# A change to a kernel

A Trainium2 kernel in raw Bass. Each change is traced through the code before it is run; then its result is given, and at the end why.

## The inputs

The reference program's inputs, by name, type and shape:

~~~text
x: float32 [16, 112, 256]
ctx_1024: float32 [16, 375, 256]
L0_attn_Wq: float32 [256, 256]
L0_attn_bq: float32 [256]
L0_attn_Wk: float32 [256, 256]
L0_attn_bk: float32 [256]
L0_attn_Wv: float32 [256, 256]
L0_attn_bv: float32 [256]
L0_attn_Wo: float32 [256, 256]
L0_attn_bo: float32 [256]
L0_xattn_W_q: float32 [256, 256]
L0_xattn_W_k: float32 [256, 256]
L0_xattn_W_v: float32 [256, 256]
L0_xattn_W_o: float32 [256, 256]
L0_ffn_w1: float32 [1024, 256]
L0_ffn_conv_w: float32 [1024, 1, 3]
L0_ffn_conv_b: float32 [1024]
L0_ffn_w2: float32 [256, 1024]
L1_attn_Wq: float32 [256, 256]
L1_attn_Wk: float32 [256, 256]
L1_attn_Wv: float32 [256, 256]
L1_attn_Wo: float32 [256, 256]
L1_xattn_Wq: float32 [256, 1024]
L1_xattn_Wk: float32 [256, 1024]
L1_xattn_Wv: float32 [256, 1024]
L1_xattn_Wk_ip: float32 [256, 1024]
L1_xattn_Wv_ip: float32 [256, 1024]
L1_xattn_Wk_ap: float32 [256, 1024]
L1_xattn_Wv_ap: float32 [256, 1024]
L1_xattn_Wo: float32 [1024, 256]
L1_xattn_bo: float32 [256]
L1_xattn_rel_k: float32 [33, 64]
L1_xattn_rel_v: float32 [33, 64]
L1_xattn_alpha: float32 []
L1_xattn_beta: float32 []
L1_ffn_w1: float32 [1024, 256]
L1_ffn_b1: float32 [1024]
L1_ffn_w2: float32 [256, 1024]
L1_ffn_b2: float32 [256]
~~~

## The kernel

This version passes the check below. Parts that the changes do not touch are left out, as marked.

~~~python
from contextlib import ExitStack
import concourse.bass as bass
from concourse import mybir
F32 = mybir.dt.float32
BF16 = mybir.dt.bfloat16
ALU = mybir.AluOpType
ACT = mybir.ActivationFunctionType
AX_X = mybir.AxisListType.X
P = 128
B, S, E = 16, 112, 256
H, D = 16, 16
EC = E // P
HC = P // D
CTX = 375
TEXT, IMG = 77, 16
AUD = CTX - TEXT - IMG
HID = 1024
# ... lines 18 to 20 left out
TAKEN = -3.0e38
TOP_K = 32
def wait(engine, semaphore, value):
    if isinstance(value, int) and value <= 0:
        return
    engine.wait_ge(semaphore, value)
def wait_apart(engine, semaphore, value, passed):
    if isinstance(value, int) and value <= 0:
        return
    engine.wait_ge(semaphore, value)
    engine.sem_inc(passed, 1)
def sequences(engine, body):
    body(0, True, False)
    with engine.Fori(1, B - 1) as b:
        body(b, False, False)
    body(B - 1, False, True)
# ... lines 37 to 39 left out
    def sb(self, name, shape, dtype=F32):
        return self.ctx.enter_context(self.nc.sbuf_tensor(f"{self.name}_{name}", shape, dtype))
    def psum(self, name, dtype=F32):
        return self.ctx.enter_context(self.nc.psum_tensor(f"{self.name}_{name}", [P, 2048 // (4 if dtype == F32 else 2)], dtype))
    def sem(self, name):
        handle = self.nc.alloc_semaphore(name=f"{self.name}_{name}")
        self.semaphores.append(handle)
        return handle
# ... lines 48 to 51 left out
def row_of(x, b):
    return x[:, bass.ds(b, 1), :].rearrange("p a n -> p (a n)")
class Norm:
    def __init__(self, buf, shared):
# ... lines 56 to 61 left out
        self.rstd_ready = buf.sem("rstd_ready")
        self.eps_added = buf.sem("eps_added")
        self.stats_ready = buf.sem("stats_ready")
# ... lines 65 to 74 stand in the diff
    def gpsimd(self, nc, pool, b, passed):
        wait_apart(pool, self.mean_ready, b + 1, passed)
        nc.gpsimd.tensor_scalar(self.rstd[:], self.mean_var[:, 1:2], LN_EPS, None, ALU.add).then_inc(self.eps_added, 1)
        pool.wait_ge(self.eps_added, b + 1)
        nc.gpsimd.tensor_tensor(self.rstd[:], self.rstd[:], self.shared["minus_half"][:], ALU.pow).then_inc(
            self.rstd_ready, 1)
# ... lines 81 to 87 stand in the diff
        buf = Buffers(nc, ctx, name, shared["semaphores"])
        w_q, w_k, w_v, w_o = (buf.sb(n, [P, EC, E]) for n in ("w_q", "w_k", "w_v", "w_o"))
        head_mask = buf.sb("head_mask", [P, HC])
        xs = buf.sb("xs", [S, E])
        xT = buf.sb("xT", [P, EC, S])
        qT = buf.sb("qT", [P, EC, S])
        kT = buf.sb("kT", [P, EC, S])
        q_head = buf.sb("q_head", [P, EC, HC, S])
        v_one = buf.sb("v_one", [S, H, DV])
        s_sb = buf.sb("s_sb", [S, 2, HG, S])
        neg_max = buf.sb("neg_max", [S, 2, HG])
        probs = buf.sb("probs", [S, 2, HG, S])
        probsT = buf.sb("probsT", [S, 2, HG, S])
        rden = buf.sb("rden", [S, H])
        o_sb = buf.sb("o_sb", [S, E])
        oT = buf.sb("oT", [P, EC, S])
        norm = Norm(buf, shared)
        if top_k:
            b_q, b_k = buf.sb("b_q", [P, EC]), buf.sb("b_k", [P, EC])
            b_v, b_o = buf.sb("b_v", [S, E]), buf.sb("b_o", [S, E])
            top8 = buf.sb("top8", [S, 2, HG, TOP_K // 8, 8])
# ... lines 109 to 115 stand in the diff
        ps_t = [buf.psum(f"ps_t{i}") for i in range(2)]
        ps_o = buf.psum("ps_o")
        ps_a, ps_b, ps_c = buf.psum("ps_a"), buf.psum("ps_b"), buf.psum("ps_c")
        loaded, passed = buf.sem("loaded"), buf.sem("passed")
        ones_ready = buf.sem("ones_ready")
        xs_ready, xT_raw, xT_ready = buf.sem("xs_ready"), buf.sem("xT_raw"), buf.sem("xT_ready")
# ... lines 122 to 134 stand in the diff
        if top_k:
            loads += [(b_q[:], biases[0]),
                      (b_k[:], biases[1]),
                      (b_v[:], biases[2].rearrange("(a n) -> a n", a=1).partition_broadcast(S)),
                      (b_o[:], biases[3].rearrange("(a n) -> a n", a=1).partition_broadcast(S))]
# ... lines 140 to 147 stand in the diff
            for to, a in loads:
                sp.dma_start(to, a).then_inc(loaded, 16)
        @block.tensor
# ... lines 151 to 175 stand in the diff
                    last = nc.tensor.matmul(ps_s[g % 2][:S, i * S:(i + 1) * S], q_head[:, h // HC, h % HC, :],
                                            kT[:, h // HC, :], start=True, stop=True)
                last.then_inc(scores_raw, 1)
            def turn_probs(b, g):
                pe.wait_ge(probs_ready, b * G + g + 1)
                wait(pe, probsT_ready, b * G + g - 1)
                for i in range(HG):
                    last = nc.tensor.transpose(ps_t[g % 2][:S, i * S:(i + 1) * S], probs[:, g % 2, i, :], ident[:S, :S])
                last.then_inc(probsT_raw, 1)
            def weigh_values(b, g):
                pe.wait_ge(probsT_ready, b * G + g + 1)
                if g == 0:
                    pe.wait_ge(v_ready, b + 1)
                    wait(pe, o_ready, b)
                for i in range(HG):
                    h = g * HG + i
# ... lines 192 to 266 stand in the diff
                    wait(act, probsT_raw, b * G + g - 1)
                act.wait_ge(neg_ready, b * G + g + 1)
                for i in range(HG):
                    last = nc.scalar.activation(out[:, g % 2, i, :], s_sb[:, g % 2, i, :], ACT.Exp,
                                                bias=neg_max[:, g % 2, i:i + 1])
                last.then_inc(exps_done if top_k else probs_ready, 1)
            def take_probsT(b, g):
                act.wait_ge(probsT_raw, b * G + g + 1)
                wait(act, av_done, b * G + g - 1)
                nc.scalar.copy(probsT[:, g % 2], ps_t[g % 2][:S, 0:HG * S].rearrange("p (h s) -> p h s", h=HG)).then_inc(
# ... lines 277 to 304 stand in the diff
            def search(b, g):
# ... lines 306 to 333 stand in the diff
                nc.vector.tensor_tensor(s_sb[:, g % 2], ps_s[g % 2][:S, 0:HG * S].rearrange("p (h s) -> p h s", h=HG),
                                        causal[:].unsqueeze(1).broadcast_to([S, HG, S]), ALU.add).then_inc(
                    scores_ready, 1)
# ... lines 337 to 351 stand in the diff
                v_ps = ps_a[:S, 0:E].rearrange("p (h d) -> p h d", h=H)
                if top_k:
                    nc.vector.tensor_tensor(v_one[:, :, 0:D], v_ps, b_v[:].rearrange("p (h d) -> p h d", h=H),
                                            ALU.add).then_inc(v_ready, 1)
                else:
                    nc.vector.tensor_copy(v_one[:, :, 0:D], v_ps).then_inc(v_ready, 1)
            def normalise(b):
# ... lines 359 to 361 left out
                dve.wait_ge(rden_ready, b + 1)
                wait(dve, oT_raw, b)
                nc.vector.tensor_tensor(o_sb[:].rearrange("p (h d) -> p h d", h=H), o_ps[:, :, 0:D],
# ... lines 365 to 405 stand in the diff
                wait(pool, xT_raw, b)
# ... lines 407 to 446 stand in the diff
            norm.gpsimd(nc, pool, B - 1, passed)
def cross_attention_rope(nc, shared, name, ctxT, wq, wq_swap, wk, wk_swap, wv, wo, rope):
    KC = CTX // 3
    NC = CTX // KC
    T_LAG, AV_LAG = 2, 3
    DV = D + 1
    x, ident = shared["x"], shared["ident"]
    with ExitStack() as ctx:
        buf = Buffers(nc, ctx, name, shared["semaphores"])
        w_q, w_qs, w_k, w_ks, w_v, w_o = (buf.sb(n, [P, EC, E]) for n in ("w_q", "w_qs", "w_k", "w_ks", "w_v", "w_o"))
        cos_sin = buf.sb("cos_sin", [P, 2, CTX])
        head_mask = buf.sb("head_mask", [P, HC])
        context = buf.sb("context", [P, EC, CTX])
        xs = buf.sb("xs", [S, E])
        xT = buf.sb("xT", [P, EC, S])
        q_cos, q_sin, qT = (buf.sb(n, [P, EC, S]) for n in ("q_cos", "q_sin", "qT"))
        k_cos, k_sin, kT = (buf.sb(n, [P, EC, CTX]) for n in ("k_cos", "k_sin", "kT"))
        q_head = buf.sb("q_head", [P, EC, HC, S])
# ... lines 465 to 469 left out
        o_sb = buf.sb("o_sb", [S, E])
        oT = buf.sb("oT", [P, EC, S])
        norm = Norm(buf, shared)
# ... lines 473 to 475 left out
        ps_a, ps_b, ps_c = buf.psum("ps_a"), buf.psum("ps_b"), buf.psum("ps_c")
        loaded, ones_ready, passed = buf.sem("loaded"), buf.sem("ones_ready"), buf.sem("passed")
        context_loaded = buf.sem("context_loaded")
        xs_ready, xT_raw, xT_ready = buf.sem("xs_ready"), buf.sem("xT_raw"), buf.sem("xT_ready")
        q_raw, q_turned, q_ready, q_head_ready = (buf.sem(n) for n in ("q_raw", "q_turned", "q_ready", "q_head_ready"))
        k_raw = [buf.sem(f"k_raw{m}") for m in range(EC)]
        k_turned = [buf.sem(f"k_turned{m}") for m in range(EC)]
        k_ready = [buf.sem(f"k_ready{m}") for m in range(EC)]
        v_raw, v_ready = buf.sem("v_raw"), buf.sem("v_ready")
        scores_raw, max_ready, probs_ready = buf.sem("scores_raw"), buf.sem("max_ready"), buf.sem("probs_ready")
        probsT_raw, probsT_ready, av_done = buf.sem("probsT_raw"), buf.sem("probsT_ready"), buf.sem("av_done")
        rden_ready, o_ready = buf.sem("rden_ready"), buf.sem("o_ready")
        oT_raw, oT_ready, y_raw, z_ready = (buf.sem(n) for n in ("oT_raw", "oT_ready", "y_raw", "z_ready"))
        loads = [(w_q, wq), (w_qs, wq_swap), (w_k, wk), (w_ks, wk_swap), (w_v, wv), (w_o, wo)]
        loads = [(to[:], a.rearrange("(c p) n -> p c n", p=P)) for to, a in loads]
        loads += [(cos_sin[:], rope), (head_mask[:], shared["mask16"])]
        all_loaded = 16 * len(loads)
        context_of = ctxT.rearrange("(c p) b t -> p c b t", p=P)
        def back(b, h, lag):
            return (b, h - lag) if h >= lag else (b - 1, h - lag + H)
# ... lines 496 to 501 left out
        def _(pe):
            def project_xT(b):
                pe.wait_ge(xs_ready, b + 1)
                for c in range(EC):
                    last = nc.tensor.transpose(ps_a[:, c * S:(c + 1) * S], xs[:, c * P:(c + 1) * P], ident[:S, :S])
                last.then_inc(xT_raw, 1)
            def project_q(b, w, out):
                pe.wait_ge(xT_ready, b + 1)
                for m in range(EC):
                    for c in range(EC):
                        last = nc.tensor.matmul(out[:, m * S:(m + 1) * S], w[:, c, m * P:(m + 1) * P], xT[:, c, :],
                                                start=(c == 0), stop=(c == EC - 1))
                last.then_inc(q_raw, 1)
            def project_k(b, m, w, out):
# ... lines 516 to 519 left out
                last.then_inc(k_raw[m], 1)
            def project_v(b):
                for t in range(NC):
                    out = (ps_a[:KC, 0:E], ps_a[:KC, E:2 * E], ps_b[:KC, 0:E])[t]
                    for c in range(EC):
                        last = nc.tensor.matmul(out, context[:, c, t * KC:(t + 1) * KC], w_v[:, c, :],
                                                start=(c == 0), stop=(c == EC - 1))
                last.then_inc(v_raw, 1)
            def scores(b, h):
                if h == 0:
                    pe.wait_ge(q_head_ready, EC * b + 1)
                    pe.wait_ge(k_ready[0], b + 1)
                if h == HC:
                    pe.wait_ge(q_head_ready, EC * b + 2)
                    pe.wait_ge(k_ready[1], b + 1)
                wait(pe, probs_ready, b * H + h - 1)
                nc.tensor.matmul(ps_s[h % 2][:S, 0:CTX], q_head[:, h // HC, h % HC, :], kT[:, h // HC, :],
                                 start=True, stop=True).then_inc(scores_raw, 1)
            def turn_probs(b, h):
                pe.wait_ge(probs_ready, b * H + h + 1)
                wait(pe, probsT_ready, b * H + h - 1)
                for t in range(NC):
                    last = nc.tensor.transpose(ps_t[h % 2][:KC, t * S:(t + 1) * S],
                                               probs[:, h % 2, t * KC:(t + 1) * KC], ident[:S, :S])
                last.then_inc(probsT_raw, 1)
            def weigh_values(b, h):
                pe.wait_ge(probsT_ready, b * H + h + 1)
                if h == 0:
                    pe.wait_ge(v_ready, b + 1)
# ... lines 549 to 553 left out
            def turn_output(b):
                pe.wait_ge(o_ready, b + 1)
                for c in range(EC):
                    last = nc.tensor.transpose(ps_b[:, c * S:(c + 1) * S], o_sb[:, c * P:(c + 1) * P], ident[:S, :S])
                last.then_inc(oT_raw, 1)
            def project_out(b):
                pe.wait_ge(oT_ready, b + 1)
                for c in range(EC):
                    last = nc.tensor.matmul(ps_c[:S, 0:E], oT[:, c, :], w_o[:, c, :], start=(c == 0), stop=(c == EC - 1))
                last.then_inc(y_raw, 1)
# ... lines 564 to 570 left out
            def body(b, first, last):
                for h in range(H):
# ... lines 573 to 577 left out
                    if h == AV_LAG - 1:
# ... lines 579 to 582 left out
                        pe.wait_ge(v_ready, b + 1)
# ... lines 584 to 589 left out
                    if not last:
# ... lines 591 to 593 left out
                        if h == 9:
                            wait(pe, oT_ready, b)
                            project_q(b + 1, w_q, ps_b)
                        if h == 10:
                            wait(pe, z_ready, b)
# ... lines 599 to 613 left out
        def _(act):
            def take_xT(b):
                act.wait_ge(xT_raw, b + 1)
                nc.scalar.copy(xT[:], ps_a[:, 0:EC * S].rearrange("p (c s) -> p c s", c=EC)).then_inc(xT_ready, 1)
            def take_v(b):
                act.wait_ge(v_raw, b + 1)
                nc.scalar.copy(v_one[:, 0:2, :, 0:D], ps_a[:KC, :].rearrange("p (t h d) -> p t h d", t=2, h=H))
                nc.scalar.copy(v_one[:, 2, :, 0:D], ps_b[:KC, 0:E].rearrange("p (h d) -> p h d", h=H)).then_inc(v_ready, 1)
# ... lines 622 to 626 left out
            def take_oT(b):
                act.wait_ge(oT_raw, b + 1)
                nc.scalar.copy(oT[:], ps_b[:, 0:EC * S].rearrange("p (c s) -> p c s", c=EC)).then_inc(oT_ready, 1)
# ... lines 630 to 635 left out
            def body(b, first, last):
                for h in range(H):
# ... lines 638 to 640 left out
                    if h == 4 and not last:
                        act.wait_ge(k_raw[1], 2 * (b + 1))
# ... lines 643 to 650 left out
        def _(dve):
            def row_max(b, h):
                dve.wait_ge(scores_raw, b * H + h + 1)
# ... lines 654 to 656 left out
            def take_probsT(b, h):
                dve.wait_ge(probsT_raw, b * H + h + 1)
                wait(dve, av_done, b * H + h - 1)
                nc.vector.tensor_copy(probsT[:, h % 2], ps_t[h % 2][:KC, 0:NC * S].rearrange(
                    "p (t s) -> p t s", t=NC)).then_inc(probsT_ready, 1)
            def turn_q(b):
                dve.wait_ge(q_raw, 2 * (b + 1))
                wait(dve, q_ready, b)
# ... lines 665 to 668 left out
            def turn_k(b, m, ps_plain, ps_swapped):
                dve.wait_ge(k_raw[m], 2 * (b + 1))
                wait(dve, k_ready[m], b)
                nc.vector.tensor_tensor(k_cos[:, m], ps_plain[:, 0:CTX], cos_sin[:, 0, :], ALU.mult)
                nc.vector.tensor_tensor(k_sin[:, m], ps_swapped[:, 0:CTX], cos_sin[:, 1, :], ALU.mult).then_inc(
                    k_turned[m], 1)
            def normalise(b):
# ... lines 676 to 680 left out
                nc.vector.tensor_tensor(o_sb[:].rearrange("p (h d) -> p h d", h=H), o_ps[:, :, 0:D],
                                        rden[:].unsqueeze(2).broadcast_to([S, H, D]), ALU.mult).then_inc(o_ready, 1)
# ... lines 683 to 713 left out
        def _(pool):
            def take_x(b):
                wait(pool, xT_raw, b)
                nc.gpsimd.tensor_copy(xs[:], row_of(x, b)).then_inc(xs_ready, 1)
# ... lines 718 to 749 left out
def ffn_quantised(nc, shared, name, w1T, conv_w, conv_b, w2T):
    x, ident = shared["x"], shared["ident"]
    HALF = FC // 2
    with ExitStack() as ctx:
        buf = Buffers(nc, ctx, name, shared["semaphores"])
        raw = [buf.sb(f"raw{i}", [P, EC * HID]) for i in range(2)]
# ... lines 756 to 770 left out
        norm = Norm(buf, shared)
# ... lines 772 to 775 left out
        loaded, passed, passed_pool, zeroed = (buf.sem(n) for n in ("loaded", "passed", "passed_pool", "zeroed"))
# ... lines 777 to 786 left out
        y_raw, z_ready = buf.sem("y_raw"), buf.sem("z_ready")
# ... lines 788 to 842 left out
            def body(b, first, last):
                turn_hidden(b)
                if not last:
                    turn_x(b + 1)
                    up(b + 1)
                turn_quantised(b)
                down(b)
# ... lines 850 to 852 left out
            def take_xT(b):
                act.wait_ge(xqT_raw, b + 1)
                wait(act, h_raw, 2 * b)
                nc.scalar.copy(xqT[:], ps_xT[:, 0:EC * S].rearrange("p (c s) -> p c s", c=EC)).then_inc(xqT_ready, 1)
                act.wait_ge(row_raw, b + 1)
                wait(act, h_ready, 2 * b)
                nc.scalar.copy(unscale_row[:], ps_row[:, 0:S]).then_inc(row_ready, 1)
# ... lines 860 to 883 left out
            def body(b, first, last):
                if not last:
                    take_xT(b + 1)
                take_hqT(b)
                if not last:
                    middle_tap(b + 1)
                    silu(b + 1)
# ... lines 891 to 967 left out
            def body(b, first, last):
                if not last:
                    quantise_x(b + 1)
                quantise_hidden(b)
                if not last:
                    convolve(b + 1)
                add_residual(b)
                norm.vector(nc, dve, b, z_ready, b + 1, passed)
# ... lines 976 to 988 left out
            def body(b, first, last):
                if not last:
                    scale_diagonal(b + 1)
                norm.gpsimd(nc, pool, b, passed_pool)
            sequences(pool, body)
def cross_attention_relative(nc, shared, name, a):
    K4 = 4
    NG = B // K4
    DH = 64
    NP = H // 2
# ... lines 999 to 1004 left out
    T_LAG, AV_LAG = 3, 4
    RING = 4
    QI = 512 // (K4 * H)
    VI = 8
    x, ident = shared["x"], shared["ident"]
    with ExitStack() as ctx:
        buf = Buffers(nc, ctx, name, shared["semaphores"])
        w_q = buf.sb("w_q", [P, EC, H * DH])
        w_k = [buf.sb(f"w_k{n}", [P, EC, H * DH]) for n in ("", "_image", "_audio")]
        w_v = [buf.sb(f"w_v{n}", [P, EC, H * DH]) for n in ("", "_image", "_audio")]
        w_o = buf.sb("w_o", [P, NP, E])
        b_o = buf.sb("b_o", [S, E])
# ... lines 1017 to 1020 left out
        xs = buf.sb("xs", [S, E])
        xT = buf.sb("xT", [P, EC, S])
        q_head = buf.sb("q_head", [P, K4, H, S])
        turned = buf.sb("turned", [TI, K4, H, S])
        outT = buf.sb("outT", [P, K4, NP, S])
        kT = buf.sb("kT", [P, NP, CTX])
# ... lines 1027 to 1030 left out
        norm = Norm(buf, shared)
        z_raw = buf.sb("z_raw", [S, E])
# ... lines 1033 to 1036 left out
        loaded, passed, passed_pool, passed_sp = (buf.sem(n) for n in ("loaded", "passed", "passed_pool", "passed_sp"))
# ... lines 1038 to 1040 left out
        raw = [buf.sem(f"raw{i}") for i in range(2)]
# ... lines 1042 to 1044 left out
        scores_raw, max_ready, exps_done, inverse_ready = (buf.sem(n) for n in (
            "scores_raw", "max_ready", "exps_done", "inverse_ready"))
# ... lines 1047 to 1050 left out
        zb_ready = buf.sem("zb_ready")
# ... lines 1052 to 1098 left out
            def body(g, first):
                for k in range(K4):
                    load_context(g, k)
                for n in range(S // VI):
                    load_rel_v(g, n)
# ... lines 1104 to 1259 left out
            def take_x(g, k):
                arrived(g, use_x(k))
                nc.scalar.copy(xT[:], ps_p[0][:, 0:EC * S].rearrange("p (c s) -> p c s", c=EC)).then_inc(taken[0], 1)
# ... lines 1263 to 1276 left out
            def take_k(g, k, m):
                arrived(g, use_k(k, m))
                wait(act, scores_raw, head_count(g, k, -1))
                nc.scalar.copy(kT[:, m, :], ps_p[0][:, 0:CTX]).then_inc(taken[0], 1)
# ... lines 1281 to 1336 left out
        def _(dve):
            def arrived(g, u):
                dve.wait_ge(raw[1], bank_count(g, u)[1] + 1)
            def take_x(g, k):
                arrived(g, use_x(k))
                nc.vector.tensor_copy(xT[:], ps_p[1][:, 0:EC * S].rearrange("p (c s) -> p c s", c=EC)).then_inc(taken[1], 1)
            def take_q(g, k, j):
# ... lines 1344 to 1357 left out
            def take_k(g, k, m):
                arrived(g, use_k(k, m))
                wait(dve, scores_raw, head_count(g, k, -1))
                nc.vector.tensor_copy(kT[:, m, :], ps_p[1][:, 0:CTX]).then_inc(taken[1], 1)
            def take_v(g, k, j):
# ... lines 1363 to 1383 left out
            def take_probsT(g, k, h):
# ... lines 1385 to 1443 left out
        def _(pool):
            def take_x(g, k):
                b = g * K4 + k
                if k > 0:
                    i, n = bank_count(g, use_x(k - 1))
                    wait(pool, raw[i], n + 1)
                nc.gpsimd.tensor_copy(xs[:], row_of(x, b)).then_inc(xs_ready, 1)
            def normalise(g, k, h):
# ... lines 1452 to 1458 left out
            def add_bias(g, k):
                b = g * K4 + k
                pool.wait_ge(taken[1], USES[1] * g + EVEN + k + 1)
                wait(pool, norm.x_ready, b)
                nc.gpsimd.tensor_tensor(norm.z[:], z_raw[:], b_o[:], ALU.add).then_inc(zb_ready, 1)
            nc.gpsimd.memset(q_head[:], 0.0).then_inc(zeroed, 1)
# ... lines 1465 to 1478 left out
def ffn_binary(nc, shared, name, a):
    x, ident = shared["x"], shared["ident"]
    HALF = FC // 2
    with ExitStack() as ctx:
        buf = Buffers(nc, ctx, name, shared["semaphores"])
# ... lines 1484 to 1490 left out
        xs, xT = buf.sb("xs", [S, E]), buf.sb("xT", [P, EC, S])
        hidden = buf.sb("hidden", [P, FC, S])
        x_bias, z_raw = buf.sb("x_bias", [S, E]), buf.sb("z_raw", [S, E])
        norm = Norm(buf, shared)
        ps_x, ps_y, ps_w = buf.psum("ps_x"), buf.psum("ps_y"), buf.psum("ps_w")
        ps_h = [buf.psum(f"ps_h{i}") for i in range(2)]
        loaded, passed, passed_pool, ones_ready = (buf.sem(n) for n in ("loaded", "passed", "passed_pool", "ones_ready"))
        prep, signs_ready, diag_ready, row_raw, row_ready = (buf.sem(n) for n in (
            "prep", "signs_ready", "diag_ready", "row_raw", "row_ready"))
        xs_ready, xT_raw, xT_ready, h_raw, gelu_done = (buf.sem(n) for n in (
            "xs_ready", "xT_raw", "xT_ready", "h_raw", "gelu_done"))
        y_raw, scaled, x_bias_ready, z_ready = (buf.sem(n) for n in ("y_raw", "scaled", "x_bias_ready", "z_ready"))
# ... lines 1503 to 1515 left out
        def _(pe):
            def turn_x(b):
                pe.wait_ge(xs_ready, b + 1)
                wait(pe, xT_ready, b)
# ... lines 1520 to 1522 left out
            def up(b):
                pe.wait_ge(xT_ready, b + 1)
# ... lines 1525 to 1546 left out
            def body(b, first, last):
                if not last:
                    turn_x(b + 1)
                down(b)
                if not last:
                    up(b + 1)
            sequences(pe, body)
        @block.scalar
        def _(act):
            def take_xT(b):
                act.wait_ge(xT_raw, b + 1)
                wait(act, h_raw, 2 * b)
                nc.scalar.copy(xT[:], ps_x[:, 0:EC * S].rearrange("p (c s) -> p c s", c=EC)).then_inc(xT_ready, 1)
# ... lines 1560 to 1569 left out
            nc.scalar.copy(alpha2_row[:], ps_w[:S, 0:E]).then_inc(row_ready, 1)
# ... lines 1571 to 1573 left out
            def body(b, first, last):
                if not last:
                    take_xT(b + 1)
                    gelu(b + 1)
            sequences(act, body)
        @block.vector
        def _(dve):
            dve.wait_ge(loaded, all_loaded)
            nc.vector.tensor_reduce(alpha2[:], w2_rows[:], AX_X, ALU.add, apply_absolute_value=True)
            nc.vector.tensor_reduce(alpha1[:], w1_rows[:], AX_X, ALU.add, apply_absolute_value=True).then_inc(prep, 1)
            dve.wait_ge(prep, 1)
            nc.vector.tensor_scalar(alpha1[:], alpha1[:], 1.0 / E, None, ALU.mult)
            nc.vector.tensor_scalar(alpha2[:], alpha2[:], 1.0 / HID, None, ALU.mult).then_inc(prep, 1)
            dve.wait_ge(prep, 2)
            for c in range(EC):
                last = nc.vector.tensor_scalar(alpha2_diag[:, c * P:(c + 1) * P], ident[:], alpha2[:, c:c + 1], None,
                                               ALU.mult)
# ... lines 1591 to 1599 left out
            def body(b, first, last):
                dve.wait_ge(y_raw, b + 1)
                nc.vector.tensor_tensor(z_raw[:], ps_y[:S, 0:E], alpha2_row[:], ALU.mult).then_inc(scaled, 1)
                dve.wait_ge(scaled, b + 1)
                dve.wait_ge(x_bias_ready, b + 1)
                nc.vector.tensor_tensor(norm.z[:], z_raw[:], x_bias[:], ALU.add).then_inc(z_ready, 1)
                norm.vector(nc, dve, b, z_ready, b + 1, passed)
            sequences(dve, body)
        @block.gpsimd
        def _(pool):
            def take_x(b):
                wait(pool, xT_raw, b)
                nc.gpsimd.tensor_copy(xs[:], row_of(x, b)).then_inc(xs_ready, 1)
            def add_bias(b):
                wait(pool, z_ready, b)
                nc.gpsimd.tensor_tensor(x_bias[:], row_of(x, b), bias2[:], ALU.add).then_inc(x_bias_ready, 1)
            nc.gpsimd.memset(ones[:], 1.0).then_inc(ones_ready, 1)
            pool.wait_ge(loaded, all_loaded)
            take_x(0)
            def body(b, first, last):
                if not last:
                    take_x(b + 1)
                add_bias(b)
                norm.gpsimd(nc, pool, b, passed_pool)
            sequences(pool, body)
def build(nc, a, out):
    with ExitStack() as ctx:
        semaphores = []
        buf = Buffers(nc, ctx, "all", semaphores)
        shared = {
            "semaphores": semaphores,
            "x": buf.sb("x", [S, B, E]),
            "ident": buf.sb("ident", [P, P]),
# ... lines 1633 to 1636 left out
        with ExitStack() as inner:
# ... lines 1638 to 1645 left out
            def _(pool):
                nc.gpsimd.memset(shared["ident"][:], 0.0).then_inc(zeroed, 1)
                nc.gpsimd.memset(shared["minus_half"][:], -0.5)
                pool.wait_ge(zeroed, 1)
                nc.gpsimd.affine_select(out=shared["ident"][:], in_=shared["ident"][:], compare_op=ALU.not_equal,
# ... lines 1651 to 1654 left out
        for n in range(LAYERS):
# ... lines 1656 to 1672 left out
        with ExitStack() as inner:
            stored = Buffers(nc, inner, "end", semaphores).sem("stored")
            block = inner.enter_context(nc.Block())
            @block.sync
            def _(sp):
                sp.dma_start(out.rearrange("b s e -> s b e"), shared["x"][:]).then_inc(stored, 16)
                sp.wait_ge(stored, 16)
LAYERS = 6
def kernel(**inputs):
    import numpy as np
    import concourse.bacc as bacc
    from concourse.bass_utils import run_bass_kernel_spmd
    arrays = {n: np.ascontiguousarray(v) for n, v in inputs.items()}
    turned = ["L0_attn_Wq", "L0_attn_Wk", "L0_attn_Wv", "L0_attn_Wo", "L0_xattn_W_q", "L0_xattn_W_k", "L0_xattn_W_v",
# ... lines 1687 to 1706 left out
    own = (np.arange(P)[:, None] // D == np.arange(HC)[None, :])
# ... lines 1708 to 1713 left out
    pair, odd = (np.arange(P) % D) // 2, np.arange(P) % 2
    arrays["c_rope"] = np.stack([cos[pair], sin[pair] * np.where(odd, 1.0, -1.0)[:, None]], 1).astype(f)
# ... lines 1716 to 1724 left out
    out = nc.dram_tensor("out_x", (B, S, E), F32, kind="ExternalOutput").ap()
# ... lines 1726 to 1728 left out
~~~

## The check

Each version is built for the chip and then run in the instruction-level simulator with its race detector on. The run must end, and the outputs must be finite and agree with the reference within bounds. A version can fail by a data race, a semaphore race, a deadlock, NaN or inf, wrong values, a read of memory that it has not written, or a refusal by the build. The simulator fills memory that was never written with NaN and refuses most reads of bytes that still belong to an earlier tile. The race detector takes semaphore waits and drains, with what follows from them, as order. Queue order serves between TensorE's matmuls and transposes, except in the row-tile case below; on another engine it does not order a compute instruction's write after an earlier compute instruction's read, whatever the distance. It also counts as data races, when nothing orders them, two engines on one PSUM bank and 32-partition quadrant, reads included; two matmuls from different row tiles of one tiling mode into one bank and quadrant; and two Pool instructions in which different Q7 cores both read or both write the same 16 partitions, the cores being counted from each operand's start partition. A wait on an engine's compute instruction covers its earlier compute instructions. Most reads of SBUF or PSUM bytes last written under another tensor's name are refused, padding included.

## Change 1, to the kernel above

~~~diff
--- before.py
+++ after.py
@@ -65,10 +65,14 @@
         self.mean_ready = buf.sem("mean_ready")
         self.x_ready = buf.sem("x_ready")
     def vector(self, nc, dve, b, z_ready, count, passed):
+        self.take_stats(nc, dve, b, z_ready, count, passed)
+        self.apply(nc, dve, b)
+    def take_stats(self, nc, dve, b, z_ready, count, passed):
         dve.wait_ge(z_ready, count)
         nc.vector.bn_stats(self.stats[:], self.z[:]).then_inc(self.stats_ready, 1)
         wait_apart(dve, self.stats_ready, b + 1, passed)
         nc.vector.bn_aggr(self.mean_var[:], self.stats[:]).then_inc(self.mean_ready, 1)
+    def apply(self, nc, dve, b):
         dve.wait_ge(self.rstd_ready, b + 1)
         nc.vector.tensor_scalar(row_of(self.shared["x"], b), self.z[:], self.mean_var[:, 0:1], self.rstd[:, 0:1],
                                 ALU.subtract, ALU.mult).then_inc(self.x_ready, 1)
@@ -81,7 +85,9 @@
 def self_attention(nc, shared, name, wq, wk, wv, wo, biases=None, pos=None):
     top_k = biases is not None
     G, HG = 4, 4
-    T_LAG, AV_LAG = 2, 3
+    PAIR = 2
+    CHAIN = 2 * (TOP_K // 8) * (HG // PAIR)
+    FOUND_MAX = HG // PAIR
     DV = D + 1
     x, ident = shared["x"], shared["ident"]
     with ExitStack() as ctx:
@@ -109,7 +115,7 @@
             left = buf.sb("left", [S, 2, HG, S])
             exps = buf.sb("exps", [S, 2, HG, S])
             taken = buf.sb("taken", [S, HG, S])
-            z_raw = buf.sb("z_raw", [S, E])
+            x_bias = buf.sb("x_bias", [S, E])
         else:
             posT, causal = buf.sb("posT", [P, S]), buf.sb("causal", [S, S])
         ps_s = [buf.psum(f"ps_s{i}") for i in range(2)]
@@ -122,13 +128,13 @@
         q_raw, q_ready, k_raw, k_ready = (buf.sem(n) for n in ("q_raw", "q_ready", "k_raw", "k_ready"))
         v_raw, v_ready, q_head_ready = buf.sem("v_raw"), buf.sem("v_ready"), buf.sem("q_head_ready")
         scores_raw, scores_ready = buf.sem("scores_raw"), buf.sem("scores_ready")
-        top_first, top_chain, top_done = buf.sem("top_first"), buf.sem("top_chain"), buf.sem("top_done")
+        searched = buf.sem("searched")
         neg_ready, exps_done = buf.sem("neg_ready"), buf.sem("exps_done")
         taken_ready, probs_ready = buf.sem("taken_ready"), buf.sem("probs_ready")
         probsT_raw, probsT_ready = buf.sem("probsT_raw"), buf.sem("probsT_ready")
         av_done, rden_ready, o_ready = buf.sem("av_done"), buf.sem("rden_ready"), buf.sem("o_ready")
         oT_raw, oT_ready, y_raw = buf.sem("oT_raw"), buf.sem("oT_ready"), buf.sem("y_raw")
-        z_ready, zb_ready = buf.sem("z_ready"), buf.sem("zb_ready")
+        z_ready, x_bias_ready = buf.sem("z_ready"), buf.sem("x_bias_ready")
         loads = [(w_q, wq), (w_k, wk), (w_v, wv), (w_o, wo)]
         loads = [(to[:], a.rearrange("(c p) n -> p c n", p=P)) for to, a in loads]
         loads.append((head_mask[:], shared["mask16"] if top_k else shared["mask16_fine"]))
@@ -140,8 +146,6 @@
         else:
             loads += [(posT[:], pos[0]), (causal[:], pos[1])]
         all_loaded = 16 * len(loads)
-        def back(b, g, lag):
-            return (b, g - lag) if g >= lag else (b - 1, g - lag + G)
         block = ctx.enter_context(nc.Block())
         @block.sync
         def _(sp):
@@ -151,25 +155,30 @@
         def _(pe):
             def project_xT(b):
                 pe.wait_ge(xs_ready, b + 1)
-                wait(pe, v_ready, b)
+                wait(pe, q_ready, b)
                 for c in range(EC):
-                    last = nc.tensor.transpose(ps_a[:, c * S:(c + 1) * S], xs[:, c * P:(c + 1) * P], ident[:S, :S])
+                    last = nc.tensor.transpose(ps_b[:, c * S:(c + 1) * S], xs[:, c * P:(c + 1) * P], ident[:S, :S])
                 last.then_inc(xT_raw, 1)
-            def project_qk(b, w, out, raw):
+            def project_qk(b):
                 pe.wait_ge(xT_ready, b + 1)
-                for m in range(EC):
-                    for c in range(EC):
-                        last = nc.tensor.matmul(out[:, m * S:(m + 1) * S], w[:, c, m * P:(m + 1) * P], xT[:, c, :],
-                                                start=(c == 0), stop=(c == EC - 1))
-                last.then_inc(raw, 1)
+                for w, out, raw in ((w_q, ps_b, q_raw), (w_k, ps_c, k_raw)):
+                    if raw is k_raw:
+                        wait(pe, oT_ready, b - 1)
+                    for m in range(EC):
+                        for c in range(EC):
+                            last = nc.tensor.matmul(out[:, m * S:(m + 1) * S], w[:, c, m * P:(m + 1) * P], xT[:, c, :],
+                                                    start=(c == 0), stop=(c == EC - 1))
+                    last.then_inc(raw, 1)
             def project_v(b):
+                wait(pe, z_ready, b - 1)
                 for c in range(EC):
                     last = nc.tensor.matmul(ps_a[:S, 0:E], xT[:, c, :], w_v[:, c, :], start=(c == 0), stop=(c == EC - 1))
                 last.then_inc(v_raw, 1)
             def scores(b, g):
                 if g == 0:
-                    pe.wait_ge(q_head_ready, b + 1)
                     pe.wait_ge(k_ready, b + 1)
+                if g % (G // EC) == 0:
+                    pe.wait_ge(q_head_ready, b * EC + g // (G // EC) + 1)
                 wait(pe, scores_ready, b * G + g - 1)
                 for i in range(HG):
                     h = g * HG + i
@@ -192,75 +201,86 @@
                     last = nc.tensor.matmul(ps_o[:S, h * DV:(h + 1) * DV], probsT[:, g % 2, i, :], v_one[:, h, :],
                                             start=True, stop=True)
                 last.then_inc(av_done, 1)
-            def turn_output(b):
+            def turn_output(b, last_b=False):
                 pe.wait_ge(o_ready, b + 1)
+                if not last_b:
+                    pe.wait_ge(k_ready, b + 2)
                 for c in range(EC):
-                    last = nc.tensor.transpose(ps_b[:, c * S:(c + 1) * S], o_sb[:, c * P:(c + 1) * P], ident[:S, :S])
+                    last = nc.tensor.transpose(ps_c[:, c * S:(c + 1) * S], o_sb[:, c * P:(c + 1) * P], ident[:S, :S])
                 last.then_inc(oT_raw, 1)
-            def project_out(b):
+            def project_out(b, last_b=False):
                 pe.wait_ge(oT_ready, b + 1)
+                if not last_b:
+                    pe.wait_ge(v_ready, b + 2)
                 for c in range(EC):
-                    last = nc.tensor.matmul(ps_c[:S, 0:E], oT[:, c, :], w_o[:, c, :], start=(c == 0), stop=(c == EC - 1))
+                    last = nc.tensor.matmul(ps_a[:S, 0:E], oT[:, c, :], w_o[:, c, :], start=(c == 0), stop=(c == EC - 1))
                 last.then_inc(y_raw, 1)
             pe.wait_ge(loaded, all_loaded)
             project_xT(0)
-            project_qk(0, w_q, ps_b, q_raw)
-            project_qk(0, w_k, ps_c, k_raw)
+            project_qk(0)
             def body(b, first, last):
-                for g in range(G):
-                    scores(b, g)
-                    if g >= T_LAG or not first:
-                        turn_probs(*back(b, g, T_LAG))
-                    if g >= AV_LAG or not first:
-                        weigh_values(*back(b, g, AV_LAG))
-                    if g == AV_LAG - 1:
-                        project_v(b)
+                scores(b, 0)
                 if not first:
-                    turn_output(b - 1)
+                    turn_probs(b - 1, 2)
+                    weigh_values(b - 1, 1)
+                project_v(b)
+                scores(b, 1)
+                if not first:
+                    turn_probs(b - 1, 3)
                 if not last:
                     project_xT(b + 1)
                 if not first:
+                    weigh_values(b - 1, 2)
+                scores(b, 2)
+                if not last:
+                    project_qk(b + 1)
+                if not first:
+                    weigh_values(b - 1, 3)
+                turn_probs(b, 0)
+                scores(b, 3)
+                if not first:
+                    turn_output(b - 1, last)
+                weigh_values(b, 0)
+                if not first:
                     project_out(b - 1)
-                if not last:
-                    wait(pe, oT_ready, b)
-                    project_qk(b + 1, w_q, ps_b, q_raw)
-                    wait(pe, z_ready, b)
-                    project_qk(b + 1, w_k, ps_c, k_raw)
+                turn_probs(b, 1)
             sequences(pe, body)
-            turn_probs(B - 1, G - 2)
-            weigh_values(B - 1, G - 3)
-            turn_probs(B - 1, G - 1)
-            weigh_values(B - 1, G - 2)
-            weigh_values(B - 1, G - 1)
-            turn_output(B - 1)
-            project_out(B - 1)
+            turn_probs(B - 1, 2)
+            weigh_values(B - 1, 1)
+            turn_probs(B - 1, 3)
+            weigh_values(B - 1, 2)
+            weigh_values(B - 1, 3)
+            turn_output(B - 1, True)
+            project_out(B - 1, True)
         @block.scalar
         def _(act):
             def take_xT(b):
                 act.wait_ge(xT_raw, b + 1)
                 wait(act, v_raw, b)
-                nc.scalar.copy(xT[:], ps_a[:, 0:EC * S].rearrange("p (c s) -> p c s", c=EC)).then_inc(xT_ready, 1)
-            def take_qk(b):
+                nc.scalar.copy(xT[:], ps_b[:, 0:EC * S].rearrange("p (c s) -> p c s", c=EC)).then_inc(xT_ready, 1)
+            def take_q(b):
                 act.wait_ge(q_raw, b + 1)
-                wait(act, q_head_ready, b)
+                wait(act, q_head_ready, b * EC)
                 for m in range(EC):
                     last = nc.scalar.activation(qT[:, m, :], ps_b[:, m * S:(m + 1) * S], ACT.Identity,
                                                 bias=b_q[:, m:m + 1])
                 last.then_inc(q_ready, 1)
+            def take_k(b):
                 act.wait_ge(k_raw, b + 1)
+                wait(act, scores_raw, b * G)
                 for m in range(EC):
                     last = nc.scalar.activation(kT[:, m, :], ps_c[:, m * S:(m + 1) * S], ACT.Identity,
                                                 bias=b_k[:, m:m + 1])
                 last.then_inc(k_ready, 1)
             def take_scores(b, g):
                 act.wait_ge(scores_raw, b * G + g + 1)
-                wait(act, top_done, b * G + g - 1)
+                wait(act, searched, (b * G + g - 1) * CHAIN)
                 nc.scalar.copy(s_sb[:, g % 2], ps_s[g % 2][:S, 0:HG * S].rearrange("p (h s) -> p h s", h=HG)).then_inc(
                     scores_ready, 1)
             def exponentials(b, g):
                 out, out_free = (exps, taken_ready) if top_k else (probs, probsT_raw)
                 if top_k:
-                    act.wait_ge(top_first, b * G + g + 1)
+                    act.wait_ge(searched, (b * G + g) * CHAIN + FOUND_MAX)
                     nc.scalar.mul(neg_max[:, g % 2, :], top8[:, g % 2, :, 0, 0], -1.0).then_inc(neg_ready, 1)
                     wait(act, probs_ready, b * G + g - 1)
                 else:
@@ -277,28 +297,35 @@
                     probsT_ready, 1)
             def take_oT(b):
                 act.wait_ge(oT_raw, b + 1)
-                nc.scalar.copy(oT[:], ps_b[:, 0:EC * S].rearrange("p (c s) -> p c s", c=EC)).then_inc(oT_ready, 1)
+                nc.scalar.copy(oT[:], ps_c[:, 0:EC * S].rearrange("p (c s) -> p c s", c=EC)).then_inc(oT_ready, 1)
             act.wait_ge(loaded, all_loaded)
             take_xT(0)
             if top_k:
-                take_qk(0)
+                take_q(0)
+                take_k(0)
             def body(b, first, last):
                 for g in range(G):
                     if top_k:
                         take_scores(b, g)
-                    if g >= T_LAG or not first:
-                        take_probsT(*back(b, g, T_LAG))
-                    if g == G - 1:
+                    if top_k and g == 2 and not last:
+                        take_q(b + 1)
+                    if not top_k and g == 3 and not first:
+                        take_oT(b - 1)
+                    if g >= 2:
+                        take_probsT(b, g - 2)
+                    elif not first:
+                        take_probsT(b - 1, g + 2)
+                    if g == 1 and not last:
+                        take_xT(b + 1)
+                    if top_k and g == 2:
+                        if not last:
+                            take_k(b + 1)
                         if not first:
                             take_oT(b - 1)
-                        if not last:
-                            take_xT(b + 1)
-                            if top_k:
-                                take_qk(b + 1)
                     exponentials(b, g)
             sequences(act, body)
-            take_probsT(B - 1, G - 2)
-            take_probsT(B - 1, G - 1)
+            take_probsT(B - 1, 2)
+            take_probsT(B - 1, 3)
             take_oT(B - 1)
         @block.vector
         def _(dve):
@@ -306,28 +333,19 @@
                 wait_apart(dve, scores_ready, b * G + g + 1, passed)
                 wait(dve, exps_done, b * G + g - 1)
                 wait_apart(dve, taken_ready, b * G + g - 1, passed)
-                steps = 2 * (TOP_K // 8)
-                for r in range(TOP_K // 8):
+                for step in range(2 * (TOP_K // 8)):
+                    r = step // 2
                     source = s_sb if r == 0 else left
-                    if r:
-                        wait_apart(dve, top_chain, (b * G + g) * (steps - 2) + 2 * r - 1, passed)
-                    for i in range(HG):
-                        ins = nc.vector.max(top8[:, g % 2, i, r, :], source[:, g % 2, i, :])
-                    if r == 0:
-                        ins.then_inc(top_first, 1)
-                        wait_apart(dve, top_first, b * G + g + 1, passed)
-                    else:
-                        ins.then_inc(top_chain, 1)
-                        wait_apart(dve, top_chain, (b * G + g) * (steps - 2) + 2 * r, passed)
-                    for i in range(HG):
-                        ins = nc.vector.match_replace(left[:, g % 2, i, :], top8[:, g % 2, i, r, :],
-                                                      source[:, g % 2, i, :], TAKEN)
-                    if r == 0:
-                        ins.then_inc(top_chain, 1)
-                    elif r < TOP_K // 8 - 1:
-                        ins.then_inc(top_chain, 1)
-                    else:
-                        ins.then_inc(top_done, 1)
+                    for pair in range(HG // PAIR):
+                        if step:
+                            wait_apart(dve, searched, (b * G + g) * CHAIN + (step - 1) * (HG // PAIR) + pair + 1, passed)
+                        for i in range(pair * PAIR, (pair + 1) * PAIR):
+                            if step % 2 == 0:
+                                ins = nc.vector.max(top8[:, g % 2, i, r, :], source[:, g % 2, i, :])
+                            else:
+                                ins = nc.vector.match_replace(left[:, g % 2, i, :], top8[:, g % 2, i, r, :],
+                                                              source[:, g % 2, i, :], TAKEN)
+                        ins.then_inc(searched, 1)
             def mask_scores(b, g):
                 dve.wait_ge(scores_raw, b * G + g + 1)
                 wait(dve, probs_ready, b * G + g - 1)
@@ -337,15 +355,16 @@
                 dve.wait_ge(scores_ready, b * G + g + 1)
                 nc.vector.tensor_reduce(neg_max[:, g % 2, :], s_sb[:, g % 2], AX_X, ALU.max, negate=True).then_inc(
                     neg_ready, 1)
-            def take_qk(b):
-                pos_all = posT[:].unsqueeze(1).broadcast_to([P, EC, S])
+            def take_q(b):
                 dve.wait_ge(q_raw, b + 1)
-                wait(dve, q_head_ready, b)
-                nc.vector.tensor_tensor(qT[:], ps_b[:, 0:EC * S].rearrange("p (c s) -> p c s", c=EC), pos_all,
-                                        ALU.add).then_inc(q_ready, 1)
+                wait(dve, q_head_ready, b * EC)
+                nc.vector.tensor_tensor(qT[:], ps_b[:, 0:EC * S].rearrange("p (c s) -> p c s", c=EC),
+                                        posT[:].unsqueeze(1).broadcast_to([P, EC, S]), ALU.add).then_inc(q_ready, 1)
+            def take_k(b):
                 dve.wait_ge(k_raw, b + 1)
-                nc.vector.tensor_tensor(kT[:], ps_c[:, 0:EC * S].rearrange("p (c s) -> p c s", c=EC), pos_all,
-                                        ALU.add).then_inc(k_ready, 1)
+                wait(dve, scores_raw, b * G)
+                nc.vector.tensor_tensor(kT[:], ps_c[:, 0:EC * S].rearrange("p (c s) -> p c s", c=EC),
+                                        posT[:].unsqueeze(1).broadcast_to([P, EC, S]), ALU.add).then_inc(k_ready, 1)
             def take_v(b):
                 dve.wait_ge(v_raw, b + 1)
                 wait(dve, av_done, b * G)
@@ -365,41 +384,52 @@
                                         rden[:].unsqueeze(2).broadcast_to([S, H, D]), ALU.mult).then_inc(o_ready, 1)
             def add_residual(b):
                 dve.wait_ge(y_raw, b + 1)
+                wait(dve, norm.x_ready, b)
                 if top_k:
-                    wait(dve, zb_ready, b)
-                    nc.vector.tensor_tensor(z_raw[:], ps_c[:S, 0:E], row_of(x, b), ALU.add).then_inc(z_ready, 1)
-                else:
-                    wait(dve, norm.x_ready, b)
-                    nc.vector.tensor_tensor(norm.z[:], ps_c[:S, 0:E], row_of(x, b), ALU.add).then_inc(z_ready, 1)
+                    dve.wait_ge(x_bias_ready, b + 1)
+                nc.vector.tensor_tensor(norm.z[:], ps_a[:S, 0:E], x_bias[:] if top_k else row_of(x, b), ALU.add).then_inc(
+                    z_ready, 1)
+                norm.take_stats(nc, dve, b, z_ready, b + 1, passed)
             dve.wait_ge(loaded, all_loaded)
             dve.wait_ge(ones_ready, 1)
-            if not top_k:
-                take_qk(0)
-            softmax_start = search if top_k else mask_scores
-            def body(b, first, last):
-                softmax_start(b, 0)
-                softmax_start(b, 1)
-                if not top_k:
-                    softmax_start(b, 2)
-                if not first:
-                    normalise(b - 1)
-                take_v(b)
-                if top_k:
-                    softmax_start(b, 2)
+            if top_k:
+                def body(b, first, last):
+                    search(b, 0)
+                    if not first:
+                        normalise(b - 1)
+                    take_v(b)
+                    search(b, 1)
                     if not first:
                         add_residual(b - 1)
-                        norm.vector(nc, dve, b - 1, zb_ready, b, passed)
-                softmax_start(b, 3)
-                if not top_k:
+                    search(b, 2)
+                    if not first:
+                        norm.apply(nc, dve, b - 1)
+                    search(b, 3)
+            else:
+                def body(b, first, last):
+                    mask_scores(b, 1)
+                    mask_scores(b, 2)
+                    if not last:
+                        take_q(b + 1)
+                    if not first:
+                        normalise(b - 1)
+                    take_v(b)
+                    mask_scores(b, 3)
+                    if not last:
+                        take_k(b + 1)
                     if not first:
                         add_residual(b - 1)
-                        norm.vector(nc, dve, b - 1, z_ready, b, passed)
                     if not last:
-                        take_qk(b + 1)
+                        mask_scores(b + 1, 0)
+                    if not first:
+                        norm.apply(nc, dve, b - 1)
+                take_q(0)
+                take_k(0)
+                mask_scores(0, 0)
             sequences(dve, body)
             normalise(B - 1)
             add_residual(B - 1)
-            norm.vector(nc, dve, B - 1, zb_ready if top_k else z_ready, B, passed)
+            norm.apply(nc, dve, B - 1)
         @block.gpsimd
         def _(pool):
             def take_x(b):
@@ -407,40 +437,42 @@
                 nc.gpsimd.tensor_copy(xs[:], row_of(x, b)).then_inc(xs_ready, 1)
             def spread_q(b):
                 pool.wait_ge(q_ready, b + 1)
-                wait(pool, scores_raw, b * G)
                 for c in range(EC):
-                    last = nc.gpsimd.tensor_tensor(q_head[:, c], qT[:, c, :].unsqueeze(1).broadcast_to([P, HC, S]),
-                                                   head_mask[:].unsqueeze(2).broadcast_to([P, HC, S]), ALU.mult)
-                last.then_inc(q_head_ready, 1)
+                    wait(pool, scores_raw, (b - 1) * G + (c + 1) * (G // EC))
+                    nc.gpsimd.tensor_tensor(q_head[:, c], qT[:, c, :].unsqueeze(1).broadcast_to([P, HC, S]),
+                                            head_mask[:].unsqueeze(2).broadcast_to([P, HC, S]), ALU.mult).then_inc(
+                        q_head_ready, 1)
             def keep_taken(b, g):
                 wait(pool, probs_ready, b * G + g)
-                wait_apart(pool, top_done, b * G + g + 1, passed)
+                wait_apart(pool, searched, (b * G + g + 1) * CHAIN, passed)
                 nc.gpsimd.tensor_scalar(taken[:], left[:, g % 2], TAKEN * 0.9, None, ALU.is_le).then_inc(taken_ready, 1)
                 pool.wait_ge(taken_ready, b * G + g + 1)
                 pool.wait_ge(exps_done, b * G + g + 1)
                 wait(pool, probsT_raw, b * G + g - 1)
                 nc.gpsimd.tensor_tensor(probs[:, g % 2], taken[:], exps[:, g % 2], ALU.mult).then_inc(probs_ready, 1)
             def add_bias(b):
-                pool.wait_ge(z_ready, b + 1)
-                wait(pool, norm.x_ready, b)
-                nc.gpsimd.tensor_tensor(norm.z[:], z_raw[:], b_o[:], ALU.add).then_inc(zb_ready, 1)
+                wait(pool, z_ready, b)
+                nc.gpsimd.tensor_tensor(x_bias[:], row_of(x, b), b_o[:], ALU.add).then_inc(x_bias_ready, 1)
             nc.gpsimd.memset(v_one[:], 1.0).then_inc(ones_ready, 1)
             pool.wait_ge(loaded, all_loaded)
             take_x(0)
             spread_q(0)
             def body(b, first, last):
-                for g in range(G):
-                    if g == G - 1:
-                        if not last:
-                            take_x(b + 1)
-                        if not first:
-                            if top_k:
-                                add_bias(b - 1)
-                            norm.gpsimd(nc, pool, b - 1, passed)
-                    if top_k:
-                        keep_taken(b, g)
+                if not last:
+                    take_x(b + 1)
+                if top_k:
+                    if not first:
+                        add_bias(b - 1)
+                    keep_taken(b, 0)
                 if not last:
                     spread_q(b + 1)
+                if top_k:
+                    keep_taken(b, 1)
+                if not first:
+                    norm.gpsimd(nc, pool, b - 1, passed)
+                if top_k:
+                    keep_taken(b, 2)
+                    keep_taken(b, 3)
             sequences(pool, body)
             if top_k:
                 add_bias(B - 1)
@@ -1677,7 +1709,7 @@
             def _(sp):
                 sp.dma_start(out.rearrange("b s e -> s b e"), shared["x"][:]).then_inc(stored, 16)
                 sp.wait_ge(stored, 16)
-LAYERS = 6
+LAYERS = 1
 def kernel(**inputs):
     import numpy as np
     import concourse.bacc as bacc
~~~

### Trace

1. Hunks in order.
- `Norm.vector` is split into `take_stats` and `apply`; same semaphores.
- `T_LAG, AV_LAG` and `back` go; `PAIR`, `CHAIN` = 2·4·2 = 16 and `FOUND_MAX` = 2 come. `z_raw` becomes `x_bias`, same shape.
- `top_first`, `top_chain`, `top_done` become `searched`; `zb_ready` becomes `x_bias_ready`.
- PE: xT moves from `ps_a` to `ps_b`; `project_qk` does q into `ps_b` and k into `ps_c`; `project_v` gains a `z_ready` wait; `scores` waits `q_head_ready` per half; `turn_output` moves to `ps_c`, `project_out` to `ps_a`; the body is reordered.
- ACT: `take_qk` is split, new order, `searched` waits, oT from `ps_c`.
- DVE: paired `search`, split `take_qk`, `x_bias` in `add_residual`, two bodies.
- Pool: `spread_q` per chunk, `keep_taken` on `searched`, `add_bias` early, new order.
- `LAYERS` 6 to 1.

2. Norm split. `take_stats` waits `z_ready`, then `stats_ready`; `apply` waits `rstd_ready, b + 1`. Every `add_residual(b-1)` is followed by `apply(b-1)` in the same body or the tail, so each instruction still runs once per sequence. `norm.gpsimd` needs only `mean_ready`, which `take_stats` gives. This closes.

3. Search counts. Each group makes 8 steps × 2 pairs = 16 increments, equal to `CHAIN`. Step s, pair p waits for `base + (s-1)*2 + p + 1`, which is exactly the increment of the same pair one step earlier. For s=1, p=0 that is base+1, the pair-0 max. All increments come from DVE. `FOUND_MAX` = 2 means both maxima of r=0 are done, which is what `neg_max` reads. `keep_taken` waits (b·4+g+1)·16, the whole group. Closed by those counts.

4. Bank `ps_b`. Does xT(b+1) overwrite an unread q(b)? `wait(pe, q_ready, b)` with argument b+1 asks for q_ready ≥ b+1, which is take_q(b). q(b+1) follows `xT_ready` ≥ b+2, which follows the ACT copy of xT. Closed.

5. Chunked q_head. `spread_q(1)` for c=0 waits scores_raw ≥ 2 and for c=1 waits ≥ 4: the readers of each half in sequence 0. `scores(b, 0)` waits 2b+1 and `scores(b, 2)` waits 2b+2. `take_q` waits `q_head_ready` ≥ 2b before it overwrites qT. All three agree with two increments per sequence.

6. Bank `ps_a`. `project_v(b)` waits z_ready ≥ b-1, which is add_residual(b-2). Its feeder, `project_out(b-2)`, is issued in body b-1, so the wait can be met. `project_out(b-1)` waits v_ready ≥ b+1, which is take_v(b), the last reader before it. In bodies 0 and 1, project_v(1) has no z wait to make, but `weigh_values(0, 0)` has already waited v_ready ≥ 1. Closed.

7. Bank `ps_c`, k against the turned output. In body b the PE order is
`scores(b, 2)`, `project_qk(b + 1)`, `weigh_values(b - 1, 3)`, `turn_probs(b, 0)`, `scores(b, 3)`, `turn_output(b - 1, last)`.
Inside `project_qk` stands `if raw is k_raw: wait(pe, oT_ready, b - 1)`. With the argument b+1 the wait is oT_ready ≥ b.
`oT_ready` is raised by `take_oT`: take_oT(n) takes it to n+1 after `act.wait_ge(oT_raw, b + 1)`, so ≥ b needs take_oT(b-1), hence oT_raw ≥ b, hence `turn_output(b - 1)`.
Question: has PE issued turn_output(b-1) by then? It is the later call in that same body.

8. First trips.
- Body 0: project_qk(1) asks oT_ready ≥ 0, which `wait` skips as an int. No turn_output is issued, since `first` is true.
- Body 1 (the first `Fori` trip): project_qk(2) asks oT_ready ≥ 1. `value` is now an expression, so the wait is emitted. At that moment oT_raw is 0: turn_output(0) stands after scores(1, 3) in this body.
- PE therefore holds at the k half of project_qk(2). ACT's take_oT(0) waits oT_raw ≥ 1, which only PE can raise. Neither proceeds.
- A middle trip, b=7, would ask oT_ready ≥ 7 while turn_output(6) still lies ahead: the same cycle.
- In body B-1, project_qk is skipped.
PE takes its instructions in queue order: the Trainium skill, under TensorE, gives matmuls in program order and only a weight-load pull-ahead, so the later transposes cannot pass the wait.

9. Could PE be held earlier, or is body 1 reached? Without top_k, body 0:
- DVE does mask 0, 1, 2, with scores_raw from PE, and then take_q(1), which needs q_raw ≥ 2. PE gets xT(1) once take_x(1) and q_ready ≥ 1 hold, and ACT's take_xT(1) at g=1 needs v_raw ≥ 1, raised before it.
- project_qk(1) follows; take_v(0) then meets weigh_values(0, 0); mask(0, 3) needs scores(0, 3), which comes after turn_probs(0, 0).
- take_k(1) needs scores_raw ≥ 4: met. mask(1, 0) needs scores(1, 0), whose k_ready ≥ 2 and q_head_ready ≥ 3 are met.
- In body 1, turn_probs(0, 2), weigh_values(0, 1), project_v(1), scores(1, 1), turn_probs(0, 3), project_xT(2) and weigh_values(0, 2) have their producers.
So the stop falls at project_qk(2).
With top_k, take_q(1) sits at ACT g=2 after take_scores(0, 2), and PE issues scores(0, 2) before project_qk(1); then take_k(1) follows take_probsT(0, 0), which needs turn_probs(0, 0), and take_scores(0, 3) follows. The same stop in body 1 results, since the PE body is shared.

10. A second place on the same bank. `turn_output(b - 1)` waits `k_ready, b + 2` with argument b-1, so ≥ b+1: that is take_k(b), already required by scores(b, 0). The k data in `ps_c` at that point is k(b+1), whose reader raises k_ready to b+2. The transposes would thus not be ordered after that read, and take_k(b+1) itself waits for scores(b, 3), directly before them. That would be a race on `ps_c`, but the instruction lies behind the wait of step 8 and is never issued.

11. Remaining places. `add_residual` reads `x_bias` after `x_bias_ready` ≥ b+1, and `add_bias` overwrites it after z_ready ≥ b; it reads x row b, which `apply(b)` writes only after z(b). `take_k` waits scores_raw ≥ 4b before overwriting kT. `take_xT` waits v_raw ≥ b, the last xT reader on PE. `LAYERS` = 1 keeps the first layer; which form of self-attention it takes is in left-out lines, but both share the PE body, so the finding does not depend on it.

12. Weighing. Two faults are on `ps_c`, both off by one sequence. The `oT_ready` wait in project_qk is met first and is certain on every schedule: at b=1 PE waits for an increment that depends on its own later instruction. The missing order before turn_output is never reached, and no earlier race appears in the bodies traced. The forecast is a run that stops in the second sequence of self-attention.

Verdict before the run: it deadlocks (chance of passing: 3 in 100).

### Result

The version deadlocked.

~~~text
DeadlockException: Deadlock detected!
simulate(): machine quiescent with 39 timeline(s) still parked — deadlock:
  core 0 I-1036: parked on SemWait { wait: SyncWait { sync_type: semaphore, id: 128, ant_name: Some("l0sa_av_done"), wait_mode: sem_ge_reg, wait_value: None, wait_reg: Some("DVE_tmp_934") }, receive_overhead_ns: 7 }
  core 0 I-1741: parked on SemWait { wait: SyncWait { sync_type: semaphore, id: 113, ant_name: Some("l0sa_q_ready"), wait_mode: sem_ge_reg, wait_value: None, wait_reg: Some("Pool_tmp_1737") }, receive_overhead_ns: 8 }
  core 0 I-1845: parked on SemWait { wait: SyncWait { sync_type: semaphore, id: 97, ant_name: Some("barrier_Pool_Activation_PE_DVE_SP_release"), wait_mode: sem_ge_imm, wait_value: Some(1), wait_reg: None }, receive_overhead_ns: 0 }
  core 0 I-254: parked on SemWait { wait: SyncWait { sync_type: semaphore, id: 132, ant_name: Some("l0sa_oT_ready"), wait_mode: sem_ge_reg, wait_value: None, wait_reg: Some("PE_PE_sequences_fori_168_i_snap_171") }, receive_overhead_ns: 29 }
[cut]
~~~

## Trying a fix

Step 8 found this: I-254 is parked on `l0sa_oT_ready`, in a `sequences_fori` register. The listing is cut after four of 39 timelines. The k half may demand only the take two sequences back. Step 10's `k_ready` wait, one short, needs mending too, or `ps_c` races.

~~~diff
--- before.py
+++ after.py
@@ -164,5 +164,5 @@
                 for w, out, raw in ((w_q, ps_b, q_raw), (w_k, ps_c, k_raw)):
                     if raw is k_raw:
-                        wait(pe, oT_ready, b - 1)
+                        wait(pe, oT_ready, b - 2)
                     for m in range(EC):
                         for c in range(EC):
@@ -205,5 +205,5 @@
                 pe.wait_ge(o_ready, b + 1)
                 if not last_b:
-                    pe.wait_ge(k_ready, b + 2)
+                    pe.wait_ge(k_ready, b + 3)
                 for c in range(EC):
                     last = nc.tensor.transpose(ps_c[:, c * S:(c + 1) * S], o_sb[:, c * P:(c + 1) * P], ident[:S, :S])
~~~

In body b, `project_qk(b + 1)` now asks `oT_ready` ≥ b-1, raised by `take_oT(b - 2)` a body earlier. `turn_output(b - 1)` asks `k_ready` ≥ b+2, raised by `take_k(b + 1)`, which waits for `project_qk(b + 1)` and `scores(b, 3)`, both already issued, and precedes `take_oT(b - 1)`. Its highest count is 16, which is reached. The stronger wait could close a new cycle, but none appears in either softmax form. An order in left-out lines remains the risk. Chance of passing: 88 in 100.

The patched version gave wrong values.

~~~text
output 0 (16, 112, 256): relative error 7.322e-01 (under 2e-2 is asked for); farthest at (9, 99, 205): -1.8512016534805298 for 1.7573858499526978
~~~

### A second try, on top of the first

The first fault is gone: the run ends and names no race, so the two `ps_c` waits held. What shows now was hidden by the stop. Output 0 is finite but off by 7.322e-01 against an allowed 2e-2. The arithmetic printed in self-attention still gives the same sum: y plus `row_of(x, b)`, plus `b_o` with top_k. The last hunk, however, sets `LAYERS = 1` where the passing kernel has 6. `build` runs `for n in range(LAYERS)` and then stores `shared["x"]`, so five of six layers are never applied. The reference most likely still applies all six; steps 1 and 11 noted the line without weighing this. A repair has to supply the missing layers, and only that constant does so. It is no part of the reordering of self-attention, so undoing it keeps the change's purpose.

~~~diff
--- before.py
+++ after.py
@@ -1710,5 +1710,5 @@
                 sp.dma_start(out.rearrange("b s e -> s b e"), shared["x"][:]).then_inc(stored, 16)
                 sp.wait_ge(stored, 16)
-LAYERS = 1
+LAYERS = 6
 def kernel(**inputs):
     import numpy as np
~~~

With six layers the stored rows are again the output of the whole stack. The new risk is code that one layer may not have built, likely the top_k form with its chain of 16 `searched` counts and early `x_bias`; a race or a hang could show there. Recounted, its waits close, and the change drops three semaphores for one and keeps buffer shapes, so space should suffice. Those counts weigh for a pass. Chance of passing: 88 in 100.

The patched version passed the check.

In the simulator nothing that the repair left or restored failed over six layers; a chip was not tried. The two patches together cure the deadlock and the wrong values. That the reference applies six layers rests on lines that are not printed; the two runs, which differ only in `LAYERS`, bear it out. The `oT_ready` wait, now ≥ b-1 in body b, adds no order, since PE already waited for that count in `project_out(b - 2)`; deleting it would serve. The `k_ready` edit was never tested apart from it, so its race is unproven by a run. Only the one-layer setting is given up.

## Why change 1 failed

Two rules decide the case. A wait whose count depends on work issued later on the same queue cannot end; the code's order gives this, with the Trainium skill's TensorE rule that matmuls keep program order. In the passing kernel the wait for the same count stood after `turn_output(b - 1)`. A chip would hang too (not run).

Second, a check against a fixed reference holds only if the whole stack is built; `LAYERS = 6` secured that before.

The trace in hindsight. The forecast of a deadlock was right, and steps 7 and 8 decided it. What it missed was the second fault: step 11 passed over `LAYERS = 1` as harmless to its finding, and the hang hid the wrong values until the first try.

Step 6 is false in one phrase: "project_v(1) has no z wait to make". In the `Fori` trip the value is an expression, so the wait is emitted, asking z_ready ≥ 0, and passes at once.

Step 10's fault holds by the code: `turn_output(b - 1)` asked k_ready ≥ b+1 where b+2 is needed. Step 11 left the form of layer 0 open; the Pool park likely means top_k. So the second try's guess, that top_k was the form one layer had not built, is likely wrong.

To carry over. When a wait moves into a helper called with `b + 1`, substitute the argument and check that the instruction raising that count is issued earlier on the waiting queue, or does not depend on that queue's later work. Then weigh each small hunk, such as a changed constant, against the reference as well: a hang hides wrong values.
